# A change to a kernel

A Trainium2 kernel in raw Bass. Each change is traced through the code before it is run; then its result is given, and at the end why.

## The inputs

From the reference program:

~~~python
kernel_name = 'mk_gnn_resnorm_d4_gnn_r8_8f13f9'
~~~

The reference program's inputs, by name, type and shape:

~~~text
x: float32 [1250, 512]
src: int32 [21250]
dst: int32 [21250]
edge_type_32: int32 [21250]
edge_type_8: int32 [21250]
edge_weight: float32 [21250]
edge_weight1: float32 [21250, 1]
node_vec1: float32 [1250, 1]
L0_gnn_basis0: float32 [4, 512, 512]
L0_gnn_comp0: float32 [8, 4]
L0_gnn_bias0: float32 [512]
L0_gnn_loop0: float32 [512, 512]
L0_gnn_basis1: float32 [4, 512, 512]
L0_gnn_comp1: float32 [8, 4]
L0_gnn_bias1: float32 [512]
L0_gnn_loop1: float32 [512, 512]
L1_gnn_bases: float32 [8, 512, 512]
L1_gnn_w_comp: float32 [32, 8]
L1_gnn_h_bias: float32 [512]
L2_gnn_W1: float32 [512, 512]
L2_gnn_b1: float32 [512]
L2_gnn_W2: float32 [512, 512]
L2_gnn_b2: float32 [512]
L3_gnn_f_w1: float32 [64, 16]
L3_gnn_f_b1: float32 [16]
L3_gnn_f_w2: float32 [16, 16]
L3_gnn_f_b2: float32 [16]
L3_gnn_s1_w: float32 [4, 16, 512]
L3_gnn_s1_b: float32 [4, 512]
L3_gnn_b1_w: float32 [4, 16, 512]
L3_gnn_b1_b: float32 [4, 512]
L3_gnn_wq: float32 [4, 512, 512]
L3_gnn_bq: float32 [4, 512]
L3_gnn_wk: float32 [4, 512, 512]
L3_gnn_bk: float32 [4, 512]
L3_gnn_wv: float32 [4, 512, 512]
L3_gnn_bv: float32 [4, 512]
L3_gnn_wo: float32 [4, 512, 512]
L3_gnn_bo: float32 [4, 512]
L3_gnn_s2_w: float32 [4, 16, 512]
L3_gnn_s2_b: float32 [4, 512]
L3_gnn_b2_w: float32 [4, 16, 512]
L3_gnn_b2_b: float32 [4, 512]
L3_gnn_m_w1: float32 [4, 512, 512]
L3_gnn_m_b1: float32 [4, 512]
L3_gnn_m_w2: float32 [4, 512, 512]
L3_gnn_m_b2: float32 [4, 512]
~~~

## The kernel

This version passes the check below. Parts that the changes do not touch are left out, as marked.

~~~python
import concourse.bass as bass
from concourse import mybir
F32R = mybir.dt.float32r
F32, I32, BF16, F16 = mybir.dt.float32, mybir.dt.int32, mybir.dt.bfloat16, mybir.dt.float16
ALU = mybir.AluOpType
ACT = mybir.ActivationFunctionType
AX = mybir.AxisListType
ds = bass.ds
ACTE, DVE = mybir.EngineType.Activation, mybir.EngineType.DVE
P = 128
N = 1250
NT = -(-N // P)
NP = NT * P
D = 512
KC = D // P
E = 21250
T = -(-E // (4 * P)) * 4
SLOTS = 8
RINGS = 4 * SLOTS * (D + P + 1)
PAD_DST = NP - 1
HEADS, BLOCKS = 4, 4
DH = D // HEADS
HALF = NT // 2
EPS = 1e-5
NEG = 1e30
FREQ, COND = 32, 16
SPANS = [(c, min(512, NP - c)) for c in range(0, NP, 512)]
class Path:
    def __init__(self, shift, unroll, tiles=1):
        self.shift, self.nodes, self.tiles = shift, 1 << shift, tiles
        self.unroll = unroll
        self.windows = NP >> shift
        self.groups = T // tiles
        self.steps = -(-(self.groups + self.windows - 1) // unroll) * unroll
        assert self.steps - self.groups <= self.windows
PATH0, PATH1, PATHC = Path(5, 16), Path(4, 13), Path(7, 4, 4)
class Token:
    def __init__(self, track, frame, base, off):
        self.track, self.frame, self.base, self.off = track, frame, base, off
class Track:
    def __init__(self, sync, name, unit):
        self.sync, self.name, self.unit = sync, name, unit
        self.sem = sync.nc.alloc_semaphore(name)
        self.base, self.off = 0, 0
        sync.tracks.append(self)
    def prime(self, engine, n):
        engine.sem_inc(self.sem, n)
        self.off += n
    def done(self, instruction, label=None):
        instruction.then_inc(self.sem, self.unit)
        self.off += self.unit
        frame = self.sync.frames[-1]
        if label is not None:
            self.sync.marks[frame, self.name, label] = self.off
        return Token(self, frame, self.base, self.off)
class Sync:
    def __init__(self, nc, counts):
        self.nc, self.counts, self.tracks = nc, counts, []
        self.frames, self.marks, self.waited, self.loops = ["top"], {}, {}, 0
        self.idle = nc.alloc_semaphore("idle")
        self.pe, self.act = Track(self, "pe_done", 1), Track(self, "act_done", 1)
        self.dve, self.pool = Track(self, "dve_done", 1), Track(self, "pool_done", 1)
    def wait(self, engine, *tokens):
        for t in tokens:
            key = (id(engine), t.track.name, t.frame, self.frames[-1])
            if self.waited.get(key, -1) < t.off:
                self.waited[key] = t.off
                self.wait_value(engine, t.track.sem, t.base + t.off)
    def wait_value(self, engine, sem, value):
        engine.wait_ge(sem, value)
        if not isinstance(value, int):
            engine.sem_inc(self.idle, 1)
    def wait_previous(self, engine, track, label):
        frame = self.frames[-1]
        per = self.counts.get(("per", frame, track.name), 1)
        mark = self.counts.get(("mark", frame, track.name, label), 1)
        self.wait_value(engine, track.sem, track.base + (mark - per))
    def meet(self):
        for engine in (self.nc.tensor, self.nc.scalar, self.nc.vector, self.nc.gpsimd, self.nc.sync):
            for t in self.tracks:
                if t.off:
                    self.wait(engine, Token(t, self.frames[-1], t.base, t.off))
    def before(self, track):
        return Token(track, self.frames[-1], track.base, 0)
    def now(self, track):
        return Token(track, self.frames[-1], track.base, track.off)
    def loop(self, trips):
        return _Loop(self, trips)
class _Loop:
    def __init__(self, sync, trips):
        self.sync, self.trips = sync, trips
# ... lines 92 to 104 left out
    def __exit__(self, *exc):
        s = self.sync
        known = {t for t, _, _ in self.saved}
        for t, base, off in self.saved:
            s.counts["per", self.frame, t.name] = t.off
            t.base, t.off = base, off + self.trips * t.off
        for (frame, name, label), off in s.marks.items():
            s.counts["mark", frame, name, label] = off
        assert all(t in known for t in s.tracks), "make tracks outside loops"
        s.frames.pop()
        return self.fori.__exit__(*exc)
class Arena:
    def __init__(self, nc):
        self.nc, self.at, self.n = nc, -(-nc.sbuf_base // 64) * 64, 0
        self.end = nc.sbuf_usable_end
    def new(self, name, shape, dtype=F32):
        size = mybir.dt.size(dtype)
        for d in shape[1:]:
            size *= d
        self.n += 1
        t = self.nc.alloc_sbuf_tensor_at(f"{name}_{self.n}", shape, dtype, offset=self.at)
        self.at += -(-size // 32) * 32
        assert self.at <= self.end, (name, self.at, self.end)
        return t
def build(nc, A, out, counts):
    S = Sync(nc, counts)
    wait, prev = S.wait, S.wait_previous
    pe, act, dve, pool, sp = nc.tensor, nc.scalar, nc.vector, nc.gpsimd, nc.sync
    S.pe.prime(pe, 32)
    M = Arena(nc)
# ... lines 135 to 145 left out
    misc_in = Track(S, "misc_in", 16)
    x_in = Track(S, "x_in", 16)
    out_done = Track(S, "out_done", 16)
    bank = [nc.alloc_psum_tensor(f"bank{b}", [P, 512], F32) for b in range(8)]
    hidden_rows = nc.dram_tensor("hidden_rows", (NP, D), F32, kind="Internal").ap()
    x1_rows = nc.dram_tensor("x1_rows", (NP, D), F32, kind="Internal").ap()
    x2_rows = nc.dram_tensor("x2_rows", (NP, D), F32, kind="Internal").ap()
    ident = M.new("ident", [P, P])
    ones = M.new("ones", [P, P])
    zero = M.new("zero", [P, 1])
    sched = {p: M.new("tile_of_step", [1, p.steps], I32) for p in (PATH0, PATH1, PATHC)}
    brow = M.new("bias_row", [1, D])
    stat = M.new("ln_stats", [P, HALF, 6])
    mv = M.new("ln_mean_var", [P, HALF, 2])
    rstd = M.new("ln_rstd", [P, HALF, 1])
    after_constants = M.at
    iota = M.new("node_iota", [P, NP + P])
    src_i = M.new("src_index", [P, T], I32)
    src_f = M.new("src_float", [P, T])
    dst_f = M.new("dst_float", [P, T])
    coef = {"L1": M.new("coef_L1", [P, 8, T])}
    after_layer1_edges = M.at
    coef |= {"L0a": M.new("coef_L0a", [P, 4, T]), "L0b": M.new("coef_L0b", [P, 4, T])}
    et_f = M.new("types_float", [P, 2, T])
    w = M.new("weights", [P, 2, T])
    comp = M.new("comp", [P, 8 * 4 * 2 + 32 * 8])
    mask = M.new("relation_mask", [P, 2, T])
    after_edges = M.at
    c0 = S.dve.done(dve.memset(ident[:], 0.0))
    c1 = S.dve.done(dve.memset(ones[:], 1.0))
    zero_ready = S.dve.done(dve.memset(zero[:], 0.0))
    wait(pool, c0)
    ident_ready = S.pool.done(pool.affine_select(
        out=ident[:], in_=ident[:], compare_op=ALU.not_equal, fill=1.0, base=0, pattern=[[-1, P]],
        channel_multiplier=1))
    iota_i = M.new("iota_int", [P, NP + P], I32)
    k1 = S.pool.done(pool.iota(iota_i[:], pattern=[[1, NP + P]], base=0, channel_multiplier=0))
    wait(dve, k1)
    iota_ready = S.dve.done(dve.tensor_copy(iota[:], iota_i[:]))
    dst_i = M.new("dst_int", [P, T], I32)
    et = M.new("types_int", [P, 2, T], I32)
    last_i = M.new("last_dst", [P, 2], I32)
    for d, s in ((src_i[:], A["src"]), (dst_i[:], A["dst"]), (et[:, 0, :], A["edge_type_8"]),
                 (et[:, 1, :], A["edge_type_32"]), (w[:, 0, :], A["edge_weight"]),
                 (w[:, 1, :], A["edge_weight1"])):
        t = misc_in.done(sp.dma_start(d, s))
    at = 0
    for name, n in (("L0_gnn_comp0", 32), ("L0_gnn_comp1", 32), ("L1_gnn_w_comp", 256)):
        row = A[name].rearrange("r b -> (r b)").rearrange("(a n) -> a n", a=1)
        t = misc_in.done(sp.dma_start(comp[:, at:at + n], bass.AP(
            tensor=row.tensor, offset=row.offset, ap=[[0, P], [1, n]])))
        at += n
    edges_in = t
    wait(dve, edges_in)
    S.dve.done(dve.tensor_copy(src_f[:], src_i[:]))
    S.dve.done(dve.tensor_copy(dst_f[:], dst_i[:]))
    et_ready = S.dve.done(dve.tensor_copy(et_f[:], et[:]))
    wait(dve, et_ready)
    def coefficients(kind, relations, outs):
        first = [S.dve.done(dve.memset(o[:], 0.0)) for o, _, _ in outs]
        wait(dve, *first)
        for r in range(relations):
            m = S.dve.done(dve.scalar_tensor_tensor(mask[:, r % 2, :], et_f[:, kind, :], float(r),
                                                    w[:, kind, :], ALU.is_equal, ALU.mult))
            wait(dve, m)
            for o, table, nb in outs:
                for b in range(nb):
                    at = table + r * nb + b
                    t = S.dve.done(dve.scalar_tensor_tensor(o[:, b, :], mask[:, r % 2, :], comp[:, at:at + 1],
                                                            o[:, b, :], ALU.mult, ALU.add))
            yield t
    for t in coefficients(0, 8, [(coef["L0a"], 0, 4)]):
        pass
    wait(dve, t)
    for n, path in enumerate((PATH0, PATH1, PATHC)):
        G, span = path.groups, path.tiles * P
        last = M.new("last", [P, 2], I32)
        key = M.new("key", [P, 2])
        hit = M.new("hit", [P, 2, path.steps])
        tf = M.new("tf", [1, path.steps])
        clear = S.dve.done(dve.memset(last[:], 0))
        wait(sp, clear)
        flat = A["dst_flat"].rearrange("(g s) -> g s", s=span)
        for c in range(-(-G // P)):
            rows = min(P, G - c * P)
            t = misc_in.done(sp.dma_start(last[0:rows, c:c + 1], flat[c * P:c * P + rows, span - 1:span],
                                       allow_slow_non_contiguous=True))
        wait(dve, t)
        a = S.dve.done(dve.tensor_single_scalar(last[:], last[:], path.shift, ALU.arith_shift_right))
        wait(dve, a)
        a = S.dve.done(dve.tensor_copy(key[:], last[:]))
        gi = M.new("gi", [P, 2], I32)
        gf = M.new("gf", [P, 2])
        b = S.pool.done(pool.iota(gi[:], pattern=[[P, 2]], base=0, channel_multiplier=1))
        wait(dve, a, b)
        b = S.dve.done(dve.tensor_copy(gf[:], gi[:]))
        wait(dve, b)
        a = S.dve.done(dve.tensor_tensor(key[:], key[:], gf[:], ALU.add))
        wait(dve, a, iota_ready)
        for c in range(-(-G // P)):
            rows = min(P, G - c * P)
            a = S.dve.done(dve.tensor_scalar(hit[0:rows, c, :], iota[0:rows, 0:path.steps], key[0:rows, c:c + 1],
                                             None, ALU.is_gt))
        wait(pe, a, c1)
        for c in range(-(-G // P)):
            rows = min(P, G - c * P)
            ins = pe.matmul(bank[n][0:1, 0:path.steps], ones[0:rows, 0:1], hit[0:rows, c, :],
                            start=c == 0, stop=c == -(-G // P) - 1)
        a = S.pe.done(ins)
        wait(dve, a)
        a = S.dve.done(dve.tensor_scalar(tf[:], bank[n][0:1, 0:path.steps], float(G - 1), None, ALU.min))
        wait(dve, a)
        sched_ready = S.dve.done(dve.tensor_copy(sched[path][:], tf[:]))
    M.at = after_edges
    def tiles_of_steps(engine, path, i):
        n = path.unroll
        return nc.values_load_multi_w_load_instructions(
            sched[path][0:1, ds(i * n, n)], engines=[engine], min_val=0, max_val=path.groups - 1)[1]
    def window_of_step(path, i, u, tile):
        return nc.snap(i * path.unroll + u - tile, engines=[DVE], min_val=0, max_val=path.windows)
    count_rows = nc.dram_tensor("count_rows", (P, NT * NP), F32, kind="Internal").ap()
    class CountSteps:
        def __init__(self):
            self.oh_src = M.new("onehot_src", [P, PATHC.tiles, NP], BF16)
            self.oh_dst = M.new("onehot_dst", [P, PATHC.tiles, P], BF16)
            self.iota16 = M.new("node_iota_16bit", [P, NP + P], F16)
            self.at = M.at
            self.count = M.new("count", [P, NT + 1, NP])
            S.dve.done(dve.tensor_copy(self.iota16[:], iota[:]))
            S.pool.done(pool.memset(self.count[:], 0.0))
            self.made, self.counted, self.added = {}, {}, {}
        def registers(self, i):
            self.groups = tiles_of_steps(DVE, PATHC, i)
            self.windows = [window_of_step(PATHC, i, u, g) for u, g in enumerate(self.groups)]
        def one_hot(self, n):
            c, q = divmod(n, PATHC.tiles)
            edge = self.groups[c] * PATHC.tiles + q
            if c == 0:
                prev(dve, S.pe, f"counted{PATHC.unroll * PATHC.tiles - PATHC.tiles + q}")
            else:
                wait(dve, self.counted[n - PATHC.tiles])
            S.dve.done(dve.tensor_scalar(self.oh_src[:, q, :], self.iota16[:, 0:NP], src_f[:, ds(edge, 1)],
                                         None, ALU.is_equal))
            self.made[n] = S.dve.done(dve.tensor_scalar(self.oh_dst[:, q, :], self.iota16[:, ds(self.windows[c] * P, P)],
                                                        dst_f[:, ds(edge, 1)], None, ALU.is_equal))
        def multiply(self, n):
            c, q = divmod(n, PATHC.tiles)
            if q == 0:
                if c >= 2:
                    wait(pe, self.added[c - 2])
                else:
                    prev(pe, S.dve, f"group{PATHC.unroll - 2 + c}_added")
            wait(pe, self.made[n])
            for m, (col, width) in enumerate(SPANS):
                ins = pe.matmul(bank[2 + 3 * (c % 2) + m][:, 0:width], self.oh_dst[:, q, :],
                                self.oh_src[:, q, col:col + width], start=q == 0, stop=q == PATHC.tiles - 1)
            self.counted[n] = S.pe.done(ins, f"counted{n}")
        def add(self, c, m):
            col, width = SPANS[m]
            wait(dve, self.counted[c * PATHC.tiles + PATHC.tiles - 1])
            if c == 0:
                prev(dve, S.dve, f"group{PATHC.unroll - 1}_added")
            else:
                wait(dve, self.added[c - 1])
            dst = self.count[:, ds(self.windows[c], 1), col:col + width].rearrange("p a n -> p (a n)")
            self.added[c] = S.dve.done(dve.tensor_tensor(dst, dst, bank[2 + 3 * (c % 2) + m][:, 0:width], ALU.add),
                                       f"group{c}_added")
        def store(self):
            self.stored = count_out.done(act.dma_start(count_rows, self.count[:, 0:NT, :].rearrange("p j n -> p (j n)")))
    def transpose_tile(src, dstT, j, b, ready, after=()):
        wait(pe, *ready)
        for k in range(KC):
            ins = pe.transpose(bank[b][:, k * P:(k + 1) * P], src[:, k * P:(k + 1) * P], ident[:])
        a = S.pe.done(ins)
        eng, tr = ((act, S.act), (dve, S.dve))[j % 2]
        wait(eng, a, *after)
        o = dstT[:, :, j * P:(j + 1) * P]
        i = bank[b][:].rearrange("p (k n) -> p k n", k=KC)
        return tr.done(act.copy(o, i) if eng is act else dve.tensor_copy(o, i))
    def normalize(tiles, ready, outs, free=()):
        n = len(tiles)
        wait(dve, *ready)
# ... lines 328 to 341 left out
    def aggregate(path, nb, co, rows, G, ready, other=None):
        U, space, ahead = path.unroll, M.at, SLOTS - 2
# ... lines 344 to 346 left out
        idx = M.new("gather_index", [P, SLOTS], I32)
# ... lines 348 to 352 left out
        S.meet()
        def last(u, ring):
            return u % ring + (U - 1 - u % ring) // ring * ring
        with S.loop(path.steps // U) as i:
            gathered, selected, multiplied, adds = {}, {}, {}, {}
            def slot_free(engine, u):
                if u < SLOTS:
                    prev(engine, S.pe, f"step{last(u, SLOTS)}")
                else:
                    wait(engine, multiplied[u - SLOTS])
            tiles_act = tiles_of_steps(ACTE, path, i)
            if other:
                other.registers(i)
            tiles = tiles_of_steps(DVE, path, i)
            windows = [window_of_step(path, i, u, tile) for u, tile in enumerate(tiles)]
            def gather(u):
                slot_free(act, u)
                s = u % SLOTS
                wait(pool, S.act.done(act.copy(idx[:, s:s + 1], src_i[:, ds(tiles_act[u], 1)])))
                gathered[u] = gather_in[s].done(pool.indirect_dma_start(
                    xs[:, s, :], None, rows, bass.IndirectOffsetOnAxis(ap=idx[:, s:s + 1], axis=0)))
            def select(u):
                slot_free(dve, u)
                selected[u] = S.dve.done(dve.scalar_tensor_tensor(
                    sel[:, u % SLOTS, :].rearrange("p (n b) -> p n b", b=nb),
                    iota[:, ds(windows[u] * path.nodes, path.nodes)].rearrange("p (n b) -> p n b", b=1)
                    .to_broadcast([P, path.nodes, nb]),
                    dst_f[:, ds(tiles[u], 1)],
                    co[:, :, ds(tiles[u], 1)].rearrange("p b t -> p t b").to_broadcast([P, path.nodes, nb]),
                    ALU.is_equal, ALU.mult))
            def add(u):
                wait(dve, multiplied[u])
                if u == 0:
                    prev(dve, S.dve, f"added{U - 1}")
                else:
                    wait(dve, adds[u - 1])
                g = G[:, ds(windows[u], 1), :].rearrange("p w d -> p (w d)")
                adds[u] = S.dve.done(dve.tensor_tensor(g, g, bank[u % banks][:], ALU.add), f"added{u}")
            for u in range(SLOTS):
                gather(u)
            for u in range(ahead):
                select(u)
            for u in range(U):
                if other:
                    other.one_hot(u)
                wait(pe, gathered[u], selected[u])
# ... lines 399 to 422 left out
        M.at = space
        done = []
# ... lines 425 to 442 left out
        return done[-2:]
    def basis_lhs(nb, G, b):
        return lambda k, js: G[:, js[0] * nb:(js[0] + len(js)) * nb, k * P:(k + 1) * P].rearrange(
            "p (j b) n -> p j b n", b=nb)[:, :, b, :]
    def plain_lhs(xT):
        return lambda k, js: xT[:, k, js[0] * P:(js[0] + len(js)) * P].rearrange("p (j n) -> p j n", n=P)
    def split(src, hi, lo, low_engine, ready, free):
        wait(act, *ready, *free)
        a = S.act.done(act.copy(hi, src))
        engine, track = low_engine
        wait(engine, a)
        return track.done(engine.tensor_tensor(lo, src, hi.bitcast(F32), ALU.subtract))
    def split_matmul(acc, lhs, rhs, start, stop):
        pe.matmul(acc, lhs[0], rhs[0], start=start, stop=False)
        pe.matmul(acc, lhs[0], rhs[1], start=False, stop=False)
        return pe.matmul(acc, lhs[1], rhs[0], start=False, stop=stop)
    def transform(products, biases, ready, epilogue, before={}, beside=iter(())):
        ring = M.new("weight_ring", [P, 4, D])
        weight_parts = M.new("weight_parts", [P, 2, 2, D], F32R)
        lhs_parts = M.new("lhs_parts", [P, 2, 2, HALF, P], F32R)
        ring_free, parts_free = [None] * 4, [None] * 2
        n, banks_free = 0, None
        wait(act, *ready)
        for half in range(2):
            js = range(half * HALF, (half + 1) * HALF)
            for m, (lhs, weight) in enumerate(products):
                if half == 0 and m in before:
                    before[m]()
                for k in range(KC):
                    r, s = n % 4, n % 2
                    if ring_free[r]:
                        wait(sp, ring_free[r])
                    loaded = chunk_in[r].done(sp.dma_start(ring[:, r, :], weight[k * P:(k + 1) * P, :]))
                    free = [parts_free[s]] if parts_free[s] else []
                    lo = split(lhs(k, js), lhs_parts[:, s, 0], lhs_parts[:, s, 1], (dve, S.dve), [], free)
                    ring_free[r] = split(ring[:, r, :], weight_parts[:, s, 0, :], weight_parts[:, s, 1, :],
                                         (pool, S.pool), [loaded], free)
                    next(beside, None)
                    wait(pe, lo, ring_free[r])
                    for j in js:
                        if m == 0 and k == 0 and banks_free:
                            wait(pe, banks_free[j % HALF])
                        ins = split_matmul(bank[j % HALF][:], [lhs_parts[:, s, q, j % HALF, :] for q in range(2)],
                                           [weight_parts[:, s, q, :] for q in range(2)], m == 0 and k == 0, False)
                    parts_free[s] = S.pe.done(ins)
                    n += 1
            for m, bias in enumerate(biases):
                wait(sp, *([free_row] if (half, m) != (0, 0) else []))
                a = misc_in.done(sp.dma_start(brow[:], bias.rearrange("(a d) -> a d", a=1)))
                wait(pe, a, *ready)
                for j in js:
                    ins = pe.matmul(bank[j % HALF][:], ones[0:1, :], brow[:], start=False,
                                    stop=m == len(biases) - 1)
                free_row = S.pe.done(ins)
            banks_free = epilogue(list(js), free_row)
        done = [S.now(t) for t in (S.pe, S.act, S.dve)]
        for engine in (pe, act, dve):
            wait(engine, *done)
        return done
    rows_of = lambda r, j: r[j * P:(j + 1) * P, :]
    M.at = after_edges
    G = M.new("G", [P, PATH0.windows + 1, D])
    after_G = M.at
    S.meet()
    M.at = after_G + RINGS
    counting = CountSteps()
    M.at = after_G
    GT_done = aggregate(PATH0, 4, coef["L0a"], A["x"], G, [sched_ready], counting)
    M.at = counting.at
    x = M.new("x", [P, NT, D])
    xT = M.new("xT", [P, KC, NP])
    h = M.new("h", [P, 2, D])
    wait(act, counting.stored)
    x_loaded = x_in.done(act.dma_start(x[:], A["x"].rearrange("(j p) d -> p j d", p=P)))
    xT_done = []
# ... lines 518 to 520 left out
    def transpose_x():
        wait(act, counting.stored)
        wait(dve, counting.stored)
        for j in range(NT):
            xT_done.append(transpose_tile(x[:, j, :], xT, j, 5 + j % 3, [x_loaded, ident_ready] +
                                          xT_done[max(0, j - 3):max(0, j - 2)]))
        wait(pe, *xT_done[-2:])
# ... lines 528 to 540 left out
    M.at = after_G
    products = [(basis_lhs(4, G, b), A["L0_gnn_basis0"][b]) for b in range(4)]
    hid = transform(products + [(plain_lhs(xT), A["L0_gnn_loop0"])], [A["L0_gnn_bias0"]], GT_done, hidden,
                    {4: transpose_x}, coefficients(0, 8, [(coef["L0b"], 32, 4)]))
    assert M.at <= counting.at
    M.at = after_G
    GT_done = aggregate(PATH0, 4, coef["L0b"], hidden_rows, G, h_stored[-2:] + hid)
    x_stored = []
    def residual_norm(rows):
        def epilogue(js, ready):
            freed = []
            wait(dve, ready)
            for j in js:
                freed.append(S.dve.done(dve.tensor_tensor(x[:, j, :], bank[j % HALF][:], x[:, j, :], ALU.add)))
            ts = normalize([x[:, j, :] for j in js], freed, [x[:, j, :] for j in js])
            if rows is not None:
                for j, t in zip(js, ts):
                    wait(sp, t)
                    x_stored.append(tile_out[j % 2].done(sp.dma_start(rows_of(rows, j), x[:, j, :])))
            return freed
        return epilogue
    products = [(basis_lhs(4, G, b), A["L0_gnn_basis1"][b]) for b in range(4)]
    nrm = transform(products + [(plain_lhs(hT), A["L0_gnn_loop1"])], [A["L0_gnn_bias1"]], GT_done + hT_done[-2:],
                    residual_norm(x1_rows),
                    {}, coefficients(1, 32, [(coef["L1"], 64, 8)]))
    M.at = after_layer1_edges
    S.meet()
    G = M.new("G1", [P, PATH1.windows + 1, D])
    keep1 = M.at
    GT_done = aggregate(PATH1, 8, coef["L1"], x1_rows, G, x_stored[-2:])
    M.at = keep1
    ring_at = M.at
    M.at = after_constants
    xt = M.new("x_tiles", [P, HALF, D])
    assert M.at <= after_layer1_edges
    M.at = ring_at
    x2_stored = {}
    def load_x1(j, free):
        wait(sp, *free)
        return tile_in[j % HALF].done(sp.dma_start(xt[:, j % HALF, :], rows_of(x1_rows, j)))
# ... lines 581 to 597 left out
    M.at = after_constants
# ... lines 599 to 667 left out
    M.at = keep2
# ... lines 669 to 704 left out
    M.at = keep2
# ... lines 706 to 709 left out
    wait, act, dve = S.wait, S.nc.scalar, S.nc.vector
# ... lines 711 to 726 left out
    wait, nc = S.wait, S.nc
    pe, act, dve, pool, sp = nc.tensor, nc.scalar, nc.vector, nc.gpsimd, nc.sync
# ... lines 729 to 740 left out
    for engine in (pool, sp, dve, act):
# ... lines 742 to 769 left out
    for m, (wt, src, K) in enumerate(((fw1, emb, 2 * FREQ), (fw2, hid, COND))):
# ... lines 771 to 774 left out
        dst = hid if m == 0 else condT[0:COND, :]
# ... lines 776 to 789 left out
def lay3(nc, A, out, S, M, bank, count, x, ident, ones, stat, mv, rstd, after_constants, brow,
         x_start, x_start_stored, condT, weights_in, projected, misc_in, out_done, last_ln, transpose_tile, normalize):
    wait, prev = S.wait, S.wait_previous
    pe, act, dve, pool, sp = nc.tensor, nc.scalar, nc.vector, nc.gpsimd, nc.sync
# ... lines 794 to 814 left out
    PT = M.new("probT", [P, NT, P])
# ... lines 816 to 821 left out
    def row_statistics(j, ready):
        wait(dve, ready)
        return S.dve.done(dve.bn_stats(stats[:, j, :], x[:, j, :]))
    def finish_statistics(a, b):
        for j in range(a, b):
            t = S.dve.done(dve.bn_aggr(means[:, j, :], stats[:, j, :]))
        wait(dve, t)
        t = S.dve.done(dve.tensor_scalar_add(rstds[:, a:b, :], means[:, a:b, 1:2], EPS))
        wait(act, t)
        t = S.act.done(act.activation(rstds[:, a:b, :], rstds[:, a:b, :], ACT.Sqrt))
        def end():
            wait(dve, t)
            wait(dve, S.dve.done(dve.reciprocal(rstds[:, a:b, :], rstds[:, a:b, :])))
        return end
# ... lines 836 to 841 left out
        def condition(j):
            if j >= 2:
                wait(pe, added[j - 2])
            for m in range(2):
                ins = pe.matmul(bank[2 * (j % 2) + m][:], condT[:, j * P:(j + 1) * P], modw[:, stage, m, :],
                                start=True, stop=True)
            conditioned[j] = S.pe.done(ins, f"conditioned{stage}")
        def norm(j):
            normed[j] = S.dve.done(dve.tensor_scalar(xn[j], x[:, j, :], means[:, j, 0:1], rstds[:, j, :],
                                                     ALU.subtract, ALU.mult))
# ... lines 852 to 877 left out
        done = []
# ... lines 879 to 895 left out
    def load_product_weight(slot, weight, free):
        wait(sp, *free)
        return weights_in[f"product{slot}"].done(sp.dma_start(
            big[:, slot, :, :], weight[ds(i, 1), :, :].rearrange("a (k p) d -> p (a k) d", p=P)))
    def broadcast(row, n):
        return bass.AP(tensor=row.tensor, offset=row.offset, ap=[[0, P], [1, n]])
    def load_queries_keys(h):
        for m, n in enumerate("qk"):
            wt = A[f"L3_gnn_w{n}"][ds(i, 1), :, ds(h * DH, DH)].rearrange("a (k p) d -> p (a k) d", p=P)
            weights_in["queries_keys"].done(sp.dma_start(hw[:, m, :, :], wt))
            t = weights_in["queries_keys"].done(sp.dma_start(
                hb[:, m:m + 1], A[f"L3_gnn_b{n}"][ds(i, 1), ds(h * DH, DH)].rearrange("a d -> d a"),
                allow_slow_non_contiguous=True))
        return t
    def load_values(h):
        weights_in["values"].done(sp.dma_start(
            hw[:, 2, :, :], A["L3_gnn_wv"][ds(i, 1), :, ds(h * DH, DH)].rearrange("a (k p) d -> p (a k) d", p=P)))
        return weights_in["values"].done(sp.dma_start(
            v_bias[:], broadcast(A["L3_gnn_bv"][ds(i, 1), ds(h * DH, DH)], DH)))
    def scale_query_bias(t):
        wait(dve, t)
        return S.dve.done(dve.tensor_scalar(hb[:, 0:1], hb[:, 0:1], scale, None, ALU.mult))
    def project_queries_keys(parts, t, scaled, free, ready):
        for m, n in parts:
            c, width = spans[n]
            wait(pe, t, *(free[n] if n in free else ready(n)))
            for k in range(KC):
                ins = pe.matmul(bank[n][:, 0:width], hw[:, m, k, :], yT[:, k, c:c + width],
                                start=k == 0, stop=k == KC - 1)
            a = S.pe.done(ins)
            wait(act, a, scaled)
            track = projected[0] if (m, n) == (1, 2) else S.act
            free[n] = [track.done(act.activation((qT, kT)[m][:, c:c + width], bank[n][:, 0:width], ACT.Identity,
                                                 bias=hb[:, m:m + 1], scale=(scale, 1.0)[m]), "projected")]
    def attention(h, more):
        begin = S.before if more else S.now
# ... lines 932 to 935 left out
        def scores(j):
            for n_, (c, width) in enumerate(seen):
                ins = pe.matmul(bank[n_][:, 0:width], qT[:, j * P:(j + 1) * P], kT[:, c:c + width],
                                start=True, stop=True)
            return S.pe.done(ins)
# ... lines 941 to 956 left out
        masked, scaled, turned, moved, mult, left = {}, {}, {}, {}, {}, {}
        for t in range(NT + 2):
# ... lines 959 to 1012 left out
            if t >= 2:
# ... lines 1014 to 1019 left out
                mult[j] = S.pe.done(ins, "values")
                wait(act, mult[j])
                left[j] = S.act.done(act.copy(attnT[:, ds(h, 1), j * P:(j + 1) * P].rearrange("p a n -> p (a n)"),
                                              bank[6 + s][:, 0:P]), "attended")
# ... lines 1024 to 1030 left out
    with S.loop(BLOCKS) as i:
        modulation_loaded = []
        for stage, names in enumerate((("s1", "b1"), ("s2", "b2"))):
# ... lines 1034 to 1039 left out
            modulation_loaded.append(t)
        wait(sp, S.before(projected[0]), S.before(projected[1]))
        loaded_qk = load_queries_keys(0)
        load_values(0)
# ... lines 1044 to 1054 left out
        hidden_loaded = S.now(weights_in["product1"])
        wait(pe, S.before(S.dve), S.before(S.act))
        y_ready, modulated = modulate(0, [], lambda: None)
        scaled = scale_query_bias(loaded_qk)
        wait(pe, modulated)
        parts = [(m, n) for n in range(3) for m in range(2)]
# ... lines 1061 to 1072 left out
        for m, (c, width) in enumerate(spans):
            wait(pe, y_ready[min(4 * m + 3, NT - 1)])
            for o in range(KC):
                b = n % 4
# ... lines 1077 to 1103 left out
EDGE_INPUTS = ("src", "dst", "edge_type_8", "edge_type_32", "edge_weight", "edge_weight1")
def kernel(**inputs):
# ... lines 1106 to 1108 left out
    arrays = {}
    for name, a in inputs.items():
        a = np.ascontiguousarray(a)
        if name in EDGE_INPUTS:
            flat = np.full(T * P, PAD_DST if name == "dst" else 0, a.dtype)
            flat[:E] = a.reshape(-1)
            if name == "dst":
                arrays["dst_flat"] = flat
            a = np.ascontiguousarray(flat.reshape(T, P).T)
        elif name in ("x", "node_vec1"):
            padded = np.zeros((NP, a.shape[1]), a.dtype)
            padded[:N] = a
# ... lines 1121 to 1123 left out
        arrays[name] = a
    counts = {}
    for final in (False, True):
        nc = bacc.Bacc("TRN2", target_bir_lowering=False, num_devices=1)
        A = {n: nc.dram_tensor(f"in_{n}", a.shape, mybir.dt.from_np(a.dtype), kind="ExternalInput").ap()
             for n, a in arrays.items()}
        out = nc.dram_tensor("out_x", (N, D), F32, kind="ExternalOutput").ap()
# ... lines 1131 to 1134 left out
~~~

## The check

Each version is built for the chip and then run in the instruction-level simulator with its race detector on. The run must end, and the outputs must be finite and agree with the reference within bounds. A version can fail by a data race, a semaphore race, a deadlock, NaN or inf, wrong values, a read of memory that it has not written, or a refusal by the build. The simulator fills memory that was never written with NaN and refuses most reads of bytes that still belong to an earlier tile.

## Change 1, to the kernel above

~~~diff
--- before.py
+++ after.py
@@ -153,23 +153,26 @@
     ident = M.new("ident", [P, P])
     ones = M.new("ones", [P, P])
     zero = M.new("zero", [P, 1])
-    sched = {p: M.new("tile_of_step", [1, p.steps], I32) for p in (PATH0, PATH1, PATHC)}
+    window_of_step = {p: M.new("window_of_step", [1, p.steps], I32) for p in (PATH0, PATH1, PATHC)}
     brow = M.new("bias_row", [1, D])
     stat = M.new("ln_stats", [P, HALF, 6])
     mv = M.new("ln_mean_var", [P, HALF, 2])
     rstd = M.new("ln_rstd", [P, HALF, 1])
     after_constants = M.at
-    iota = M.new("node_iota", [P, NP + P])
-    src_i = M.new("src_index", [P, T], I32)
-    src_f = M.new("src_float", [P, T])
-    dst_f = M.new("dst_float", [P, T])
-    coef = {"L1": M.new("coef_L1", [P, 8, T])}
+    iota = M.new("iota", [P, 2 * P])
+    src_i = {p: M.new("src_index", [P, p.steps], I32) for p in (PATH1,)}
+    place = {p: M.new("place_in_window", [P, p.steps]) for p in (PATH1,)}
+    coef = {"L1": M.new("coef_L1", [P, 8, PATH1.steps])}
     after_layer1_edges = M.at
-    coef |= {"L0a": M.new("coef_L0a", [P, 4, T]), "L0b": M.new("coef_L0b", [P, 4, T])}
-    et_f = M.new("types_float", [P, 2, T])
-    w = M.new("weights", [P, 2, T])
+    src_i[PATH0] = M.new("src_index", [P, PATH0.steps], I32)
+    place |= {PATH0: M.new("place_in_window", [P, PATH0.steps]),
+              PATHC: M.new("place_in_window", [P, PATHC.steps * PATHC.tiles])}
+    src_f = M.new("src_float", [P, PATHC.steps * PATHC.tiles])
+    coef |= {"L0a": M.new("coef_L0a", [P, 4, PATH0.steps]), "L0b": M.new("coef_L0b", [P, 4, PATH0.steps])}
+    types = {p: M.new("types", [P, p.steps]) for p in (PATH0, PATH1)}
+    weights = {p: M.new("weights", [P, p.steps]) for p in (PATH0, PATH1)}
     comp = M.new("comp", [P, 8 * 4 * 2 + 32 * 8])
-    mask = M.new("relation_mask", [P, 2, T])
+    mask = M.new("relation_mask", [P, 2, max(PATH0.steps, PATH1.steps)])
     after_edges = M.at
     c0 = S.dve.done(dve.memset(ident[:], 0.0))
     c1 = S.dve.done(dve.memset(ones[:], 1.0))
@@ -178,116 +181,166 @@
     ident_ready = S.pool.done(pool.affine_select(
         out=ident[:], in_=ident[:], compare_op=ALU.not_equal, fill=1.0, base=0, pattern=[[-1, P]],
         channel_multiplier=1))
-    iota_i = M.new("iota_int", [P, NP + P], I32)
-    k1 = S.pool.done(pool.iota(iota_i[:], pattern=[[1, NP + P]], base=0, channel_multiplier=0))
+    iota_i = M.new("iota_int", [P, NP], I32)
+    k1 = S.pool.done(pool.iota(iota_i[:], pattern=[[1, NP]], base=0, channel_multiplier=0))
     wait(dve, k1)
-    iota_ready = S.dve.done(dve.tensor_copy(iota[:], iota_i[:]))
-    dst_i = M.new("dst_int", [P, T], I32)
-    et = M.new("types_int", [P, 2, T], I32)
-    last_i = M.new("last_dst", [P, 2], I32)
-    for d, s in ((src_i[:], A["src"]), (dst_i[:], A["dst"]), (et[:, 0, :], A["edge_type_8"]),
-                 (et[:, 1, :], A["edge_type_32"]), (w[:, 0, :], A["edge_weight"]),
-                 (w[:, 1, :], A["edge_weight1"])):
-        t = misc_in.done(sp.dma_start(d, s))
+    iota_ready = S.dve.done(dve.tensor_copy(iota[:], iota_i[:, 0:2 * P]))
+    group_i = M.new("group_int", [P, 2], I32)
+    group = M.new("group", [P, 2])
+    t = S.pool.done(pool.iota(group_i[:], pattern=[[P, 2]], base=0, channel_multiplier=1))
+    wait(dve, t)
+    group_ready = S.dve.done(dve.tensor_copy(group[:], group_i[:]))
     at = 0
     for name, n in (("L0_gnn_comp0", 32), ("L0_gnn_comp1", 32), ("L1_gnn_w_comp", 256)):
         row = A[name].rearrange("r b -> (r b)").rearrange("(a n) -> a n", a=1)
-        t = misc_in.done(sp.dma_start(comp[:, at:at + n], bass.AP(
+        misc_in.done(sp.dma_start(comp[:, at:at + n], bass.AP(
             tensor=row.tensor, offset=row.offset, ap=[[0, P], [1, n]])))
         at += n
-    edges_in = t
-    wait(dve, edges_in)
-    S.dve.done(dve.tensor_copy(src_f[:], src_i[:]))
-    S.dve.done(dve.tensor_copy(dst_f[:], dst_i[:]))
-    et_ready = S.dve.done(dve.tensor_copy(et_f[:], et[:]))
-    wait(dve, et_ready)
-    def coefficients(kind, relations, outs):
+    def chunks(groups):
+        return [(c, min(P, groups - c * P)) for c in range(-(-groups // P))]
+    raw = {}
+    for n, name in enumerate(EDGE_INPUTS):
+        dtype = F32 if "weight" in name else I32
+        raw[name] = M.new(name, [P, 2, P], dtype), M.new(name + "_float", [P, 2, P]), dtype
+        for c, rows in chunks(T):
+            misc_in.done(sp.dma_start(raw[name][0][0:rows, c, :],
+                                      A[name][c * P * P:(c * P + rows) * P].rearrange("(t e) -> t e", e=P)))
+    for name in ("src", "dst"):
+        raw[name, "group"] = (M.new(name + "_groups", [P, PATHC.tiles, P], I32),
+                              M.new(name + "_groups_float", [P, PATHC.tiles, P]), I32)
+        misc_in.done(sp.dma_start(raw[name, "group"][0][0:PATHC.groups],
+                                  A[name].rearrange("(t q e) -> t q e", e=P, q=PATHC.tiles)))
+    ends = {}
+    for path in (PATH0, PATHC):
+        ends[path] = M.new("last_dst", [P, 2, 2], I32)
+        clear = S.dve.done(dve.memset(ends[path][:], 0))
+        wait(sp, clear)
+        flat = A["dst"].rearrange("(g s) -> g s", s=path.tiles * P)
+        for c, rows in chunks(path.groups):
+            for before in range(2):
+                skip = 1 if before and c == 0 else 0
+                t = misc_in.done(sp.dma_start(
+                    ends[path][skip:rows, c, before:before + 1],
+                    flat[c * P + skip - before:c * P + rows - before, path.tiles * P - 1:path.tiles * P],
+                    allow_slow_non_contiguous=True))
+    ends[PATH1] = ends[PATH0]
+    wait(dve, t)
+    edges = {}
+    for key, (i_, f_, dtype) in raw.items():
+        if dtype is F32:
+            edges[key] = i_
+        else:
+            for c, rows in [(slice(None), PATHC.groups)] if isinstance(key, tuple) else chunks(T):
+                t = S.dve.done(dve.tensor_copy(f_[0:rows, c, :], i_[0:rows, c, :]))
+            edges[key] = f_
+    edges_ready = t
+    wait(dve, group_ready, iota_ready)
+    banks_left = {}
+    used = [0]
+    def by_step(lhs, onehot, path, out):
+        b = used[0] % 8
+        used[0] += 1
+        wait(pe, *([banks_left[b]] if b in banks_left else []))
+        parts = chunks(path.groups)
+        for c, rows in parts:
+            ins = pe.matmul(bank[b][:, 0:path.steps], lhs(c, rows), onehot(c, rows), start=c == 0, stop=c == len(parts) - 1)
+        wait(dve, S.pe.done(ins))
+        banks_left[b] = out(bank[b][:, 0:path.steps])
+        return banks_left[b]
+    for path in (PATHC, PATH0, PATH1):
+        window = M.new("window_of_group", [P, 2, 2], I32)
+        key = M.new("key", [P, 2, 2])
+        hit = M.new("passed", [P, 2, 2, path.steps])
+        onehot = M.new("tile_of_step_onehot", [P, 2, path.steps])
+        start = M.new("window_start", [P, path.steps])
+        steps = path.steps
+        a = S.dve.done(dve.tensor_single_scalar(window[:], ends[path][:], path.shift, ALU.arith_shift_right))
+        wait(dve, a)
+        a = S.dve.done(dve.tensor_copy(key[:], window[:]))
+        wait(dve, a)
+        S.dve.done(dve.tensor_tensor(key[:, :, 0], key[:, :, 0], group[:], ALU.add))
+        a = S.dve.done(dve.scalar_tensor_tensor(key[:, :, 1], key[:, :, 1], -1.0, group[:], ALU.add, ALU.add))
+        wait(dve, a)
+        for c, rows in chunks(path.groups):
+            for before in range(2):
+                a = S.dve.done(dve.tensor_scalar(hit[0:rows, c, before, :], iota[0:rows, 0:steps],
+                                                 key[0:rows, c, before:before + 1], None, ALU.is_gt))
+            wait(dve, a)
+            a = S.dve.done(dve.tensor_tensor(onehot[0:rows, c, :], hit[0:rows, c, 1, :], hit[0:rows, c, 0, :],
+                                             ALU.subtract))
+        wait(pe, a, c1, edges_ready)
+        def windows(tiles_passed):
+            a = S.dve.done(dve.tensor_tensor(start[:], iota[:, 0:steps], tiles_passed, ALU.subtract))
+            wait(dve, a)
+            S.dve.done(dve.tensor_copy(window_of_step[path][:], start[0:1, :]))
+            a = S.dve.done(dve.tensor_scalar(start[:], start[:], float(path.nodes), None, ALU.mult))
+            wait(dve, a)
+            return a
+        by_step(lambda c, rows: ones[0:rows, :], lambda c, rows: hit[0:rows, c, 0, :], path, windows)
+        def gather_steps(data, out, minus=None):
+            return by_step(lambda c, rows: data(c, rows), lambda c, rows: onehot[0:rows, c, :], path,
+                           lambda got: S.dve.done(dve.tensor_tensor(out, got, minus, ALU.subtract) if minus is not None
+                                                  else dve.tensor_copy(out, got)))
+        if path is PATHC:
+            for q in range(path.tiles):
+                pick = lambda t: t[:].rearrange("p (s q) -> p s q", q=path.tiles)[:, :, q]
+                gather_steps(lambda c, rows: edges["src", "group"][0:rows, q, :], pick(src_f))
+                by_step_done = gather_steps(lambda c, rows: edges["dst", "group"][0:rows, q, :], pick(place[path]), start[:])
+        else:
+            kind = ("_8", "edge_weight") if path is PATH0 else ("_32", "edge_weight1")
+            for key_, out_ in (("src", src_i[path]), ("edge_type" + kind[0], types[path]), (kind[1], weights[path])):
+                gather_steps(lambda c, rows: edges[key_][0:rows, c, :], out_[:])
+            by_step_done = gather_steps(lambda c, rows: edges["dst"][0:rows, c, :], place[path][:], start[:])
+    wait(dve, by_step_done)
+    S.meet()
+    def coefficients(path, relations, outs):
         first = [S.dve.done(dve.memset(o[:], 0.0)) for o, _, _ in outs]
         wait(dve, *first)
         for r in range(relations):
-            m = S.dve.done(dve.scalar_tensor_tensor(mask[:, r % 2, :], et_f[:, kind, :], float(r),
-                                                    w[:, kind, :], ALU.is_equal, ALU.mult))
+            m = S.dve.done(dve.scalar_tensor_tensor(mask[:, r % 2, 0:path.steps], types[path][:], float(r),
+                                                    weights[path][:], ALU.is_equal, ALU.mult))
             wait(dve, m)
             for o, table, nb in outs:
                 for b in range(nb):
                     at = table + r * nb + b
-                    t = S.dve.done(dve.scalar_tensor_tensor(o[:, b, :], mask[:, r % 2, :], comp[:, at:at + 1],
+                    t = S.dve.done(dve.scalar_tensor_tensor(o[:, b, :], mask[:, r % 2, 0:path.steps], comp[:, at:at + 1],
                                                             o[:, b, :], ALU.mult, ALU.add))
             yield t
-    for t in coefficients(0, 8, [(coef["L0a"], 0, 4)]):
+    for t in coefficients(PATH0, 8, [(coef["L0a"], 0, 4)]):
         pass
     wait(dve, t)
-    for n, path in enumerate((PATH0, PATH1, PATHC)):
-        G, span = path.groups, path.tiles * P
-        last = M.new("last", [P, 2], I32)
-        key = M.new("key", [P, 2])
-        hit = M.new("hit", [P, 2, path.steps])
-        tf = M.new("tf", [1, path.steps])
-        clear = S.dve.done(dve.memset(last[:], 0))
-        wait(sp, clear)
-        flat = A["dst_flat"].rearrange("(g s) -> g s", s=span)
-        for c in range(-(-G // P)):
-            rows = min(P, G - c * P)
-            t = misc_in.done(sp.dma_start(last[0:rows, c:c + 1], flat[c * P:c * P + rows, span - 1:span],
-                                       allow_slow_non_contiguous=True))
-        wait(dve, t)
-        a = S.dve.done(dve.tensor_single_scalar(last[:], last[:], path.shift, ALU.arith_shift_right))
-        wait(dve, a)
-        a = S.dve.done(dve.tensor_copy(key[:], last[:]))
-        gi = M.new("gi", [P, 2], I32)
-        gf = M.new("gf", [P, 2])
-        b = S.pool.done(pool.iota(gi[:], pattern=[[P, 2]], base=0, channel_multiplier=1))
-        wait(dve, a, b)
-        b = S.dve.done(dve.tensor_copy(gf[:], gi[:]))
-        wait(dve, b)
-        a = S.dve.done(dve.tensor_tensor(key[:], key[:], gf[:], ALU.add))
-        wait(dve, a, iota_ready)
-        for c in range(-(-G // P)):
-            rows = min(P, G - c * P)
-            a = S.dve.done(dve.tensor_scalar(hit[0:rows, c, :], iota[0:rows, 0:path.steps], key[0:rows, c:c + 1],
-                                             None, ALU.is_gt))
-        wait(pe, a, c1)
-        for c in range(-(-G // P)):
-            rows = min(P, G - c * P)
-            ins = pe.matmul(bank[n][0:1, 0:path.steps], ones[0:rows, 0:1], hit[0:rows, c, :],
-                            start=c == 0, stop=c == -(-G // P) - 1)
-        a = S.pe.done(ins)
-        wait(dve, a)
-        a = S.dve.done(dve.tensor_scalar(tf[:], bank[n][0:1, 0:path.steps], float(G - 1), None, ALU.min))
-        wait(dve, a)
-        sched_ready = S.dve.done(dve.tensor_copy(sched[path][:], tf[:]))
     M.at = after_edges
-    def tiles_of_steps(engine, path, i):
+    def windows_of_steps(path, i):
         n = path.unroll
         return nc.values_load_multi_w_load_instructions(
-            sched[path][0:1, ds(i * n, n)], engines=[engine], min_val=0, max_val=path.groups - 1)[1]
-    def window_of_step(path, i, u, tile):
-        return nc.snap(i * path.unroll + u - tile, engines=[DVE], min_val=0, max_val=path.windows)
+            window_of_step[path][0:1, ds(i * n, n)], engines=[DVE], min_val=0, max_val=path.windows)[1]
     count_rows = nc.dram_tensor("count_rows", (P, NT * NP), F32, kind="Internal").ap()
     class CountSteps:
         def __init__(self):
             self.oh_src = M.new("onehot_src", [P, PATHC.tiles, NP], BF16)
             self.oh_dst = M.new("onehot_dst", [P, PATHC.tiles, P], BF16)
-            self.iota16 = M.new("node_iota_16bit", [P, NP + P], F16)
+            self.iota16 = M.new("node_iota_16bit", [P, NP], F16)
             self.at = M.at
             self.count = M.new("count", [P, NT + 1, NP])
-            S.dve.done(dve.tensor_copy(self.iota16[:], iota[:]))
+            S.pool.done(pool.iota(self.iota16[:], pattern=[[1, NP]], base=0, channel_multiplier=0,
+                                  allow_small_or_imprecise_dtypes=True))
             S.pool.done(pool.memset(self.count[:], 0.0))
             self.made, self.counted, self.added = {}, {}, {}
-        def registers(self, i):
-            self.groups = tiles_of_steps(DVE, PATHC, i)
-            self.windows = [window_of_step(PATHC, i, u, g) for u, g in enumerate(self.groups)]
+        def begin(self, i):
+            self.i = i
+        def registers(self):
+            self.windows = windows_of_steps(PATHC, self.i)
         def one_hot(self, n):
             c, q = divmod(n, PATHC.tiles)
-            edge = self.groups[c] * PATHC.tiles + q
+            step_tile = ds(self.i * (PATHC.unroll * PATHC.tiles) + n, 1)
             if c == 0:
                 prev(dve, S.pe, f"counted{PATHC.unroll * PATHC.tiles - PATHC.tiles + q}")
             else:
                 wait(dve, self.counted[n - PATHC.tiles])
-            S.dve.done(dve.tensor_scalar(self.oh_src[:, q, :], self.iota16[:, 0:NP], src_f[:, ds(edge, 1)],
+            S.dve.done(dve.tensor_scalar(self.oh_src[:, q, :], self.iota16[:, 0:NP], src_f[:, step_tile],
                                          None, ALU.is_equal))
-            self.made[n] = S.dve.done(dve.tensor_scalar(self.oh_dst[:, q, :], self.iota16[:, ds(self.windows[c] * P, P)],
-                                                        dst_f[:, ds(edge, 1)], None, ALU.is_equal))
+            self.made[n] = S.dve.done(dve.tensor_scalar(self.oh_dst[:, q, :], self.iota16[:, 0:P],
+                                                        place[PATHC][:, step_tile], None, ALU.is_equal))
         def multiply(self, n):
             c, q = divmod(n, PATHC.tiles)
             if q == 0:
@@ -360,25 +413,20 @@
                     prev(engine, S.pe, f"step{last(u, SLOTS)}")
                 else:
                     wait(engine, multiplied[u - SLOTS])
-            tiles_act = tiles_of_steps(ACTE, path, i)
-            if other:
-                other.registers(i)
-            tiles = tiles_of_steps(DVE, path, i)
-            windows = [window_of_step(path, i, u, tile) for u, tile in enumerate(tiles)]
             def gather(u):
+                s = u % SLOTS
                 slot_free(act, u)
-                s = u % SLOTS
-                wait(pool, S.act.done(act.copy(idx[:, s:s + 1], src_i[:, ds(tiles_act[u], 1)])))
+                wait(pool, S.act.done(act.copy(idx[:, s:s + 1], src_i[path][:, ds(i * U + u, 1)])))
                 gathered[u] = gather_in[s].done(pool.indirect_dma_start(
                     xs[:, s, :], None, rows, bass.IndirectOffsetOnAxis(ap=idx[:, s:s + 1], axis=0)))
             def select(u):
                 slot_free(dve, u)
                 selected[u] = S.dve.done(dve.scalar_tensor_tensor(
                     sel[:, u % SLOTS, :].rearrange("p (n b) -> p n b", b=nb),
-                    iota[:, ds(windows[u] * path.nodes, path.nodes)].rearrange("p (n b) -> p n b", b=1)
+                    iota[:, 0:path.nodes].rearrange("p (n b) -> p n b", b=1)
                     .to_broadcast([P, path.nodes, nb]),
-                    dst_f[:, ds(tiles[u], 1)],
-                    co[:, :, ds(tiles[u], 1)].rearrange("p b t -> p t b").to_broadcast([P, path.nodes, nb]),
+                    place[path][:, ds(i * U + u, 1)],
+                    co[:, :, ds(i * U + u, 1)].rearrange("p b t -> p t b").to_broadcast([P, path.nodes, nb]),
                     ALU.is_equal, ALU.mult))
             def add(u):
                 wait(dve, multiplied[u])
@@ -390,8 +438,13 @@
                 adds[u] = S.dve.done(dve.tensor_tensor(g, g, bank[u % banks][:], ALU.add), f"added{u}")
             for u in range(SLOTS):
                 gather(u)
+            if other:
+                other.begin(i)
             for u in range(ahead):
                 select(u)
+            windows = windows_of_steps(path, i)
+            if other:
+                other.registers()
             for u in range(U):
                 if other:
                     other.one_hot(u)
@@ -507,7 +560,7 @@
     M.at = after_G + RINGS
     counting = CountSteps()
     M.at = after_G
-    GT_done = aggregate(PATH0, 4, coef["L0a"], A["x"], G, [sched_ready], counting)
+    GT_done = aggregate(PATH0, 4, coef["L0a"], A["x"], G, [], counting)
     M.at = counting.at
     x = M.new("x", [P, NT, D])
     xT = M.new("xT", [P, KC, NP])
@@ -541,7 +594,7 @@
     M.at = after_G
     products = [(basis_lhs(4, G, b), A["L0_gnn_basis0"][b]) for b in range(4)]
     hid = transform(products + [(plain_lhs(xT), A["L0_gnn_loop0"])], [A["L0_gnn_bias0"]], GT_done, hidden,
-                    {4: transpose_x}, coefficients(0, 8, [(coef["L0b"], 32, 4)]))
+                    {4: transpose_x}, coefficients(PATH0, 8, [(coef["L0b"], 32, 4)]))
     assert M.at <= counting.at
     M.at = after_G
     GT_done = aggregate(PATH0, 4, coef["L0b"], hidden_rows, G, h_stored[-2:] + hid)
@@ -562,7 +615,7 @@
     products = [(basis_lhs(4, G, b), A["L0_gnn_basis1"][b]) for b in range(4)]
     nrm = transform(products + [(plain_lhs(hT), A["L0_gnn_loop1"])], [A["L0_gnn_bias1"]], GT_done + hT_done[-2:],
                     residual_norm(x1_rows),
-                    {}, coefficients(1, 32, [(coef["L1"], 64, 8)]))
+                    {}, coefficients(PATH1, 32, [(coef["L1"], 64, 8)]))
     M.at = after_layer1_edges
     S.meet()
     G = M.new("G1", [P, PATH1.windows + 1, D])
@@ -1112,9 +1165,7 @@
         if name in EDGE_INPUTS:
             flat = np.full(T * P, PAD_DST if name == "dst" else 0, a.dtype)
             flat[:E] = a.reshape(-1)
-            if name == "dst":
-                arrays["dst_flat"] = flat
-            a = np.ascontiguousarray(flat.reshape(T, P).T)
+            a = flat
         elif name in ("x", "node_vec1"):
             padded = np.zeros((NP, a.shape[1]), a.dtype)
             padded[:N] = a
~~~

### Trace

1. Hunks, in order.
- Allocations: `sched` becomes `window_of_step`; `iota` shrinks to [P, 256]; `src_i`, `place`, `coef`, `types`, `weights` and `mask` are sized per step.
- Prologue: new `group`, `raw`, `ends`, `edges` and `by_step` (banks 0 to 7 in rotation), the per-path loop and a new `S.meet()`. DMAs go on `misc_in`; `coefficients` moves after the loop.
- `CountSteps`: `iota16` is written by `pool.iota` in F16; `one_hot` reads `src_f` and `place[PATHC]` by step.
- `aggregate`: `gather` and `select` index by `i * U + u`; `windows` is loaded later.
- Calls: `[sched_ready]` becomes `[]`; `coefficients` takes a path.
- Host: edge arrays stay flat; `dst_flat` is removed.

2. Sizes. T = ceil(21250/512)·4 = 168 and NP = 1280. PATH0: 40 windows, ceil(207/16)·16 = 208 steps. PATH1: 80 windows, ceil(247/13)·13 = 247 steps. PATHC: 42 groups, 10 windows, 52 steps, so 13 trips, equal to 208/16. The largest read `iota[:, 0:steps]` is 247 of 256 columns, and 247 fp32 fit one bank. `chunks(168)` is (0,128),(1,40). The source slice for c=1 ends at 168·128 = T·P, in bounds.

3. Unwritten bytes. `raw[name][0]` chunk 1 is written on rows 0:40, and both the float copy and the matmul read `0:rows` only. `ends` is cleared whole before `window[:]` reads it. With c=0 and before=1, rows 1:128 take `flat[0:127]`, and row 0 stays 0, so key1 = 0 − 1 + 0 = −1. With c=1 and before=1, rows 0:40 take `flat[127:167]`. Both pairs have matching counts.

4. `misc_in` counts. `comp` gives 3 DMAs, `raw` 12, the groups 2, `ends[PATH0]` 4 and `ends[PATHC]` 2: 23 DMAs, value 368. The only new wait on it before `S.meet()` is `wait(dve, t)` on the last token, which is the full count. The Trainium skill, DMA: Bandwidth & Descriptors, warns that a partial count on a shared semaphore can be filled by another DMA in flight; a wait for the total of all issued DMAs cannot be met early. PE reads the F32 weights straight from `raw`, behind `edges_ready`, a DVE copy issued after that wait.

5. DVE neighbours in the path loop. `window` → wait → `key` copy → wait → two disjoint writes of `key` → `wait(dve, a)`. That token belongs to the second write, and its `dve_done` value counts both. `hit` → wait → `onehot`. `wait(pe, a, c1, edges_ready)` covers the last `onehot` and so every `hit`. In `windows`, `start` is written and waited on, then `tensor_copy(window_of_step, start[0:1])` reads it and the next instruction, `tensor_scalar(start, start, ...)`, overwrites it with no wait between. Is this same-engine write-after-read ordered? The Trainium skill, VectorE: DVE Perf Modes, states that the next op does not issue until the pipe has drained and warns only that this does not protect a read after a write. Here the reader comes first and has consumed its input before the writer issues, so on that statement the pair is closed. It remains a possible finding for a stricter race detector. The closing `wait(dve, a)` protects the later reads of `start`.

6. PSUM rotation. PATHC makes 1+8 calls (banks 0..7, then 0), PATH0 makes 5 (banks 1..5) and PATH1 makes 5 (6, 7, 0, 1, 2). Every reuse does `wait(pe, banks_left[b])` on the DVE reader's token, and DVE waits on `S.pe.done(ins)`. Each group opens with `start=c == 0`. Each DVE instruction has one PSUM input. The writes through `pick` are strided SBUF outputs, disjoint per q. The lambdas capture `q` and `key_` but are called at once.

7. Schedule arithmetic. key0[g] = w[g] + g and key1[g] = w[g−1] + g − 1 = key0[g−1]. `onehot[g, s]` is 1 when key0[g−1] < s ≤ key0[g], the same tile the old count of passed keys chose. The window is s minus tiles passed, as before whenever the old clamp was inactive. For PATH0 the last key is 39 + 167 = 206, since PAD_DST = 1279 and 1279>>5 = 39. At s = 207 no row is hot, tiles passed is 168, the window is 39, src is 0, the weight is 0 and so `coef` is 0. That step adds zeros, where the old code sent it to the spare window 40. For PATH1 the last key is 79 + 167 = 246 = steps − 1, so no step is idle.

8. The idle step of PATHC. The last key is 9 + 41 = 50, and steps run to 51. At s = 51 no row is hot: `src_f` = 0 and the gathered dst = 0. Tiles passed is 42, so the window is 9 and `start` = 1152. `place` = 0 − 1152 = −1152, which matches no value of `iota16[:, 0:P]`. `oh_dst` is all zero and nothing is added to `count`. For PATH0 at s = 207, `place` = −1248 likewise. A fault would need an idle step with window 0, which the padded dst excludes.

9. Exactness. `src_i` is produced by an fp32 matmul of values up to 1279 with a 0/1 matrix, then copied to I32, and `place` is compared with `is_equal`. Both operands are F32 and each output sums one value with zeros, so an fp32 product returns it unchanged. The weights pass the same way. How the chip splits an fp32 matmul internally, the Trainium skill does not say. F16 holds integers to 2048 exactly, and the `iota` call sets the flag for a small dtype.

10. Reuse of bytes. The scratch above `after_edges` is reallocated to `G`. All scratch reads end before the new `S.meet()`, and the later `S.meet()` after `G` precedes the `CountSteps` writes. `iota16` now comes from Pool; `S.meet()` in `aggregate` before the loop makes DVE wait for `pool_done`. The same meet covers `window_of_step`, `src_i` and `place`. `types`, `weights`, `mask` and `comp` lie below `after_edges` and are read by the L1 coefficients before `M.at = after_layer1_edges`; `src_i[PATH1]`, `place[PATH1]` and `coef["L1"]` lie below that mark.

11. Space. `after_layer1_edges` before: 5632 + 3·672 + 5376 = 13024 bytes. After: 1024 + 992 + 992 + 7904 = 10912. `xt` is 5·512·4 = 10240, so `assert M.at <= after_layer1_edges` holds with 672 bytes spare. The rest up to `after_edges` before: 5376 + 1344 + 1344 + 1280 + 1344 = 10688, total 23712. After: 4·832 + 6656 + 2·(832 + 992) + 1280 + 1984 = 16896, total 27808. Everything above moves up by 4096 bytes, less 256 for `iota16`. Visible peak from `after_edges`: G 83968, RINGS 20512, one-hots 11264, `iota16` 2560, `count` 56320, sum 174624; with 27808 and about 6.3 KiB of constants, about 208,800 bytes. The Trainium skill, SBUF — State Buffer, gives about 208 KiB usable, 212,992 bytes, which leaves about 4,200. After `counting.at`, `x`, `xT` and `h` take 45056, less than `count`; lines 518 to 520 are left out.

12. Loop indices. `i * U + u` peaks at 207 and 246, and `step_tile` at 12·16 + 15 = 207 of 208 columns. `windows` is assigned before `add` can run. Lines 399 to 422 are left out.

13. Weighing. No fault is certain on any schedule. The possible ones, in order: the unwaited overwrite of `start`, closed by DVE issue after the drain; the 4 KiB space margin; a refusal of the F16 `iota`. The riskiest new cross-engine access is the bank reuse in `by_step`, closed by `wait(pe, banks_left[b])`. The forecast is a pass.

Verdict before the run: it passes the check (chance of passing: 66 in 100).

### Result

The version failed with a data race.

~~~text
RaceCondition: Single-core race (core 0)
WRITE(window_start_52_155) without proper synchronization with prior op READ(window_start_52_155) which is DVE instruction #26, but this WRITE is only synchronized with DVE instructions through #25.
Prior Instruction I-172 : DVE TensorCopy wait:S[dve_done]>=25 out=[dt.int32@window_of_step_6_57_set:[[52, 1], [1, 52]]] in=[dt.float32@window_start_52_155_set:[[52, 1], [1, 52]]]  update:S[dve_done]++1
Current Instruction I-173 : DVE TensorScalarPtr out=[dt.float32@window_start_52_155_set:[[52, 128], [1, 52]]] in=[dt.float32@window_start_52_155_set:[[52, 128], [1, 52]], 128] op0=AluOpType.mult reverse0=False op1=AluOpType.bypass reverse1=False apply_transpose=False is_tensor_scalar_addr=False is_scalar_tensor_tensor=False is_tensor_tensor_scan=False negate_second_output=False  update:S[dve_done]++1
~~~

## Trying a fix

Step 5 named this pair. I-172, the `tensor_copy` into `window_of_step[path]`, is DVE instruction #26; I-173 overwrites `start` while synchronised only through #25. The overwrite needs a wait on the copy's own token. The unwaited `key` writes are disjoint, so nothing else needs mending.

~~~diff
--- before.py
+++ after.py
@@ -273,5 +273,5 @@
             a = S.dve.done(dve.tensor_tensor(start[:], iota[:, 0:steps], tiles_passed, ALU.subtract))
             wait(dve, a)
-            S.dve.done(dve.tensor_copy(window_of_step[path][:], start[0:1, :]))
+            wait(dve, S.dve.done(dve.tensor_copy(window_of_step[path][:], start[0:1, :])))
             a = S.dve.done(dve.tensor_scalar(start[:], start[:], float(path.nodes), None, ALU.mult))
             wait(dve, a)
~~~

The added wait makes the in-place `tensor_scalar` start at `dve_done` 26 or later, after the copy has read `start`, and it does so for all three paths. It waits for an increment already issued ahead of it on DVE, so it cannot deadlock, and it changes no count or space. The remaining risk is a fault the race hid: the F16 `iota`, exactness of the fp32 matmuls, or the left-out lines. A pass is likely. Chance of passing: 82 in 100.

The patched version passed the check.

The run confirms that waiting on the copy's own token clears the report and that no later fault shows in the simulator; the patched version was not run on a chip. The patch cures the fault: it orders the overwrite after the reader. It gives up the chance for the multiply to start before the copy completes, once per path. Writing the product to a buffer of its own would be another place to mend, at the cost of space.

## Why change 1 failed

The deciding rule behind the message: between two DVE compute instructions, a write after a read of the same bytes needs a semaphore wait or an explicit drain that covers the reader, even on one engine's queue. Before the change, each path made its own `tf`, the last copy read it into `sched[path]`, and nothing wrote `tf` afterwards.

Whether a chip is harmed is not settled. The Trainium skill, VectorE: DVE Perf Modes, says the next op does not start until the pipe empties, which the checker does not credit. The same page calls the drain no visibility fence and says an op that is not held starts earlier. The stale reads it reports for missing semaphores are read-after-write only. If the write did overtake the read, entries of `window_of_step[path]` could hold windows multiplied by `path.nodes`, which is 128 for the `PATHC` pair in the message (not run).

The trace in hindsight. Step 5 found the exact pair and dismissed it: "the reader comes first and has consumed its input before the writer issues, so on that statement the pair is closed." It left a report open only as "a possible finding for a stricter race detector", which is what came. The cited page adds that an op that is not held starts earlier, a warning the step left out. The multiply has the same SBUF start quadrant for input and output as the copy, so by that page's model it is likely not held. The code showed that the copy's token is discarded. Step 13 ranked this fault first and still forecast a pass. The patched version leaves the space use and the F16 `iota` unchanged, so those two suspicions were no faults in the simulator. Step 11's "about 6.3 KiB of constants" recounts to 5376 bytes from the printed allocations up to `after_constants`.

To carry over. When a raw Bass change adds a DVE, ScalarE or GpSimd compute instruction that overwrites bytes, in place or not, check that it is ordered by waits or an explicit drain after every earlier reader of those bytes as well as after the last writer, compute readers on its own engine included. A discarded `S.dve.done(...)` token on a reader is a sign to look for; it is harmless where a later token of the same track is waited on before the overwrite.
